# A change to a kernel

A Trainium2 kernel in raw Bass. Each change is traced through the code before it is run; then its result is given, and at the end why.

## The inputs

The reference program's inputs, by name, type and shape:

~~~text
x: float32 [1250, 512]
src: int32 [41250]
dst: int32 [41250]
edge_attr_8: float32 [41250, 8]
L0_gnn_ln_g: float32 [512]
L0_gnn_ln_b: float32 [512]
L0_gnn_Wq: float32 [512, 512]
L0_gnn_bq: float32 [512]
L0_gnn_Wk: float32 [512, 512]
L0_gnn_bk: float32 [512]
L0_gnn_Wv: float32 [512, 512]
L0_gnn_bv: float32 [512]
L0_gnn_W1: float32 [512, 512]
L0_gnn_b1: float32 [512]
L0_gnn_W2: float32 [512, 512]
L0_gnn_b2: float32 [512]
L0_mix_Wq: float32 [512, 512]
L0_mix_bq: float32 [512]
L0_mix_Wk: float32 [512, 512]
L0_mix_bk: float32 [512]
L0_mix_Wv: float32 [512, 512]
L0_mix_bv: float32 [512]
L0_mix_Wp: float32 [512, 512]
L0_mix_bp: float32 [512]
~~~

## The kernel

This version passes the check below. Parts that the changes do not touch are left out, as marked.

~~~python
import concourse.bass as bass
from concourse import mybir
from contextlib import ExitStack
F32 = mybir.dt.float32
BF16 = mybir.dt.bfloat16
I32 = mybir.dt.int32
U32 = mybir.dt.uint32
ALU = mybir.AluOpType
ACT = mybir.ActivationFunctionType
AX = mybir.AxisListType
N, D, H = 1250, 512, 8
HD = D // H
E = 41250
P = 125
NT = N // P
T = E // P
KC = D // 128
LO = 114
HI = -(-N // LO)
CAT = LO + HI
ROW = 2 + H
G = 3
SG = 15
NG = T // G
NS = T // SG
HV = HD + 1
BIG = 3.0e38
RNE = 12582912.0
RNE256 = RNE * 256
SCALE = HD ** -0.5
EPS = 1e-5
ZC = 1000
ZR = 10
ZD = N * N * H // (P * ZC * ZR)
class Count:
    def __init__(self, eng, sem):
        self.eng, self.sem, self.n, self.adds = eng, sem, 0, 0
    def inc(self, instruction):
        instruction.then_inc(self.sem, 1)
        self.n = self.n + 1
        self.adds += 1
    def link(self, instruction):
        self.inc(instruction)
        self.eng.wait_ge(self.sem, self.n)
def steps(eng, total, unroll, head=None, tail=0, chains=()):
    head = unroll if head is None else head
    passes = (total - head - tail) // unroll
    assert passes > 0 and head + passes * unroll + tail == total
    def run(step):
        for s in range(head):
            if s == head - unroll:
                at = [(c.n, c.adds) for c in chains]
            step(s, s % unroll)
        per = [c.adds - a[1] for c, a in zip(chains, at)]
        start = [(c.n, c.adds) for c in chains]
        with eng.Fori(0, passes) as i:
            for c, a, p in zip(chains, start, per):
                c.n = i * p + a[0]
            for j in range(unroll):
                step(i * unroll + (head + j), (head + j) % unroll)
            assert [c.adds - a[1] for c, a in zip(chains, start)] == per
        for c, a, p in zip(chains, start, per):
            c.n = a[0] + passes * p
        for s in range(total - tail, total):
            step(s, s % unroll)
    return run
def past(s, n):
    return s >= n if isinstance(s, int) else True
def gps_layer(nc, x, src, dst, w_edge, ln_g, ln_b, Wq, bq, Wk, bk, Wv, bv, W1, b1, W2, b2,
              mWq, mbq, mWk, mbk, mWv, mbv, mWp, mbp, out, dbg=None):
    ctx = ExitStack()
    with ctx:
        ctx.enter_context(nc.allow_non_contiguous_dma(reason="columns of biases; rows of edges"))
        def sb(name, shape, dt=F32):
            return ctx.enter_context(nc.sbuf_tensor(name, shape, dt))
        def sem(name):
            return ctx.enter_context(nc.semaphore(name))
        def dram(name, shape):
            return nc.dram_tensor(name, shape, F32).ap()
# ... lines 80 to 82 left out
        XN = sb("XN", [P, NT, D])
        V1 = sb("V1", [P, NT, H, HV])
        W = [sb(f"W{i}", [128, KC, D]) for i in range(3)]
        KQ = sb("KQ", [128, 10000])
        XR = sb("XR", [128, 15600])
        ident = sb("ident", [128, 128])
# ... lines 89 to 95 left out
        cols = sb("cols", [128, 6, KC])
        qbias = sb("qbias", [128, KC])
        minus1 = sb("minus1", [128, 1])
        eps_c = sb("eps_c", [128, 1])
# ... lines 100 to 107 left out
        sel = sb("sel", [P, G, HI])
# ... lines 109 to 111 left out
        mv = sb("mv", [P, 2])
        rstd = sb("rstd", [P, 2])
        ta = [sb(f"ta{i}", [P, D]) for i in range(2)]
        tb = [sb(f"tb{i}", [128, KC, 128]) for i in range(2)]
# ... lines 116 to 120 left out
        KT = KQ[:, 0:5000].rearrange("p (k n) -> p k n", k=KC)
        QT = KQ[:, 5000:10000].rearrange("p (k n) -> p k n", k=KC)
        QM = KT
        hist = XR[0:CAT, 0:HI * T].rearrange("p (h t) -> p h t", h=HI)
        hist_flat = XR[0:LO, 0:HI * T]
        cum = XR[0:LO, 3640:3640 + HI * T + 1]
        baseA = XR[0:CAT, 8192:8192 + HI * T // 2].bitcast(BF16).rearrange("p (h t) -> p h t", h=HI)
        baseB = XR[0:CAT, 10010:10010 + HI * T // 2].bitcast(BF16).rearrange("p (h t) -> p h t", h=HI)
        qz = [XR[:, 8200 + 1000 * i:9200 + 1000 * i].rearrange("p (k b n) -> p k b n", k=KC, b=2) for i in range(2)]
        stage = [XR[0:P, 4096 * i:4096 * i + 4096] for i in range(2)]
        rows = XR[0:P, 0:T * ROW].rearrange("p (t c) -> p t c", c=ROW)
        Z0 = T * ROW
# ... lines 133 to 143 left out
        PT = [KQ[0:P, 0:10000].rearrange("p (t o h) -> p t o h", t=NT, h=H),
              XR[0:P, 0:10000].rearrange("p (t o h) -> p t o h", t=NT, h=H)]
        def kq(i, shape):
            a = KQ[0:shape[0], 5000 + 520 * i:5000 + 520 * i + 512]
            return a
# ... lines 149 to 156 left out
        bank = [ctx.enter_context(nc.psum_tensor(f"bank{i}", [128, 512], F32)) for i in range(8)]
        s_ldE, s_ldW, s_ldx, s_ldb, s_ldwm, s_ldwp, s_ldw12, s_ldbm = (sem(n) for n in (
            "edges_loaded", "weights_loaded", "x_loaded", "biases_loaded", "mix_weights_loaded",
            "proj_loaded", "w12_loaded", "mix_biases_loaded"))
        s_ldb2 = sem("b2_loaded")
        s_const = sem("consts_ready")
        s_zero = sem("zeroed")
        s_d = sem("dve_chain")
# ... lines 165 to 175 left out
        s_catT = sem("catT_ready")
        s_eq = sem("equal_ready")
        s_rank = sem("rank_ready")
        s_bse = sem("base_gathered")
        s_pos = sem("pos_ready")
        s_xh = sem("normed")
        s_xhT = sem("normed_transposed")
        s_x2 = sem("x2T_ready")
        s_qk = sem("qkv_ready")
        s_qe = sem("q_evacuated")
        s_ve = sem("kv_evacuated")
        s_qs = sem("q_staged")
        s_sc = sem("score_bank_ready")
        s_sa = sem("score_even_evacuated")
        s_sd = sem("score_odd_evacuated")
# ... lines 191 to 233 left out
        s_sq = sem("sqrt_ready")
        s_var = sem("var_ready")
        s_out = sem("out_stored")
        block = ctx.enter_context(nc.Block())
        wv = lambda a: a.rearrange("(k p) n -> p k n", p=128)
# ... lines 239 to 251 left out
            def feed_a(g, half):
                if past(g, 2):
                    sp.wait_ge(s_Adone[half], (g + (-half)) * (8 * SG))
                sp.dma_start(payr[half][:, :, 2:ROW], w_tiles[:, bass.ds(g * SG, SG), :]).then_inc(s_feed[half], 16)
                sp.wait_ge(s_pos, (g + 1) * (SG // G))
                sp.dma_start(payr[half][:, :, 0:2], od[:, bass.ds(g * SG, SG), :]).then_inc(s_feed[half], 16)
                sp.dma_start(idxr[half][:, :], pos[:, bass.ds(g * SG, SG)]).then_inc(s_feed[half], 16)
# ... lines 259 to 268 left out
            def drain(half, g):
                sp.dma_start(score[:, bass.ds(g * SG, SG), :],
                             payr[half][:, :, :].rearrange("p t c -> p (t c)")[:, 0:SG * H].rearrange("p (t h) -> p t h", h=H)).then_inc(s_drain[half], 16)
            def feed_b(g, half):
                if past(g, 2):
                    sp.wait_ge(s_Bdone[half], (g + (-half)) * (8 * SG))
                    drain(half, g + (-2))
                sp.dma_start(idxr[half][:, :], idxB[:, bass.ds(g * SG, SG)]).then_inc(s_feedB[half], 16)
# ... lines 277 to 283 left out
            def feed_c(g, half):
                if past(g, 2):
                    sp.wait_ge(s_Cdone[half], (g + (-half)) * (8 * SG))
                sp.dma_start(payr[half][:, :, :].rearrange("p t c -> p (t c)")[:, 0:SG * H].rearrange("p (t h) -> p t h", h=H),
                             probs[:, bass.ds(g * SG, SG), :]).then_inc(s_feedC[half], 16)
                sp.dma_start(idxr[half][:, :], idxC[:, bass.ds(g * SG, SG)]).then_inc(s_feedC[half], 16)
# ... lines 290 to 293 left out
            def tail(c, half):
                if past(c, 2):
                    sp.wait_ge(s_pv, c + (-1))
                sp.dma_start(PT[half].rearrange("p t o h -> p t (o h)"), pt[:, :, bass.ds(c * (P * H), P * H)]).then_inc(s_ptl[half], 16)
                if past(c, 1):
                    sp.wait_ge(s_fin, c)
                sp.dma_start(tc[:, :], x[bass.ds(c * P, P), :]).then_inc(s_xrl, 16)
# ... lines 301 to 304 left out
        def _(pool):
            pool.memset(ident[:, :], 0.0).then_inc(s_const, 1)
            pool.memset(negtri[:, :], -2.0).then_inc(s_const, 1)
            pool.memset(tri[:, :], 1.0).then_inc(s_const, 1)
            pool.memset(zero[:, :], 0.0).then_inc(s_const, 1)
            pool.memset(ones[:, :], 1.0).then_inc(s_const, 1)
            pool.memset(minus1[:, :], -1.0).then_inc(s_const, 1)
            pool.memset(eps_c[:, :], EPS).then_inc(s_const, 1)
            pool.memset(V1[:, :, :, HD:HV], 1.0).then_inc(s_const, 1)
            pool.memset(halo[:, :, :], -1.0).then_inc(s_const, 1)
            pool.iota(iota_i[:, :], [[1, CAT]], base=0, channel_multiplier=0).then_inc(s_const, 1)
            pool.wait_ge(s_const, 10)
            pool.affine_select(out=ident[:, :], in_=ident[:, :], compare_op=ALU.not_equal, fill=1.0,
                               base=0, pattern=[[-1, 128]], channel_multiplier=1).then_inc(s_const, 1)
            pool.affine_select(out=negtri[:, :], in_=negtri[:, :], compare_op=ALU.is_ge, fill=0.0,
                               base=0, pattern=[[1, 128]], channel_multiplier=-1).then_inc(s_const, 1)
            pool.affine_select(out=tri[:, :], in_=tri[:, :], compare_op=ALU.is_gt, fill=0.0,
                               base=0, pattern=[[1, LO]], channel_multiplier=-1).then_inc(s_const, 1)
            pc = Count(pool, s_p)
            def wait_apart(semaphore, value):
                if value is not None:
                    pool.wait_ge(semaphore, value)
                if not (isinstance(pc.n, int) and pc.n == 0):
                    pool.wait_ge(s_p, pc.n)
                pc.inc(pool.tensor_tensor(out=idle[0:1, 0:1], in0=minus1[0:1, :], in1=minus1[0:1, :], op=ALU.add))
            def stream(feed, per, done, emit):
                def body(g, half):
                    wait_apart(feed[half], (g + (-half)) * (per // 2) + per)
                    emit(g, half, done[half])
                steps(pool, NS, 2, chains=(pc,))(body)
            def scatter_rows(g, half, done):
                for k in range(SG):
                    pool.indirect_dma_start(out=sorted_rows, out_offset=bass.IndirectOffsetOnAxis(ap=idxr[half][:, k:k + 1], axis=0),
                                            in_=payr[half][:, k, :], in_offset=None).then_inc(done, 16)
            stream(s_feed, 48, s_Adone, scatter_rows)
            for half in range(2):
                pool.wait_ge(s_st[half], 16 * 15)
            def gather_scores(g, half, done):
                wait_apart(s_drain[half], (g + (-half)) * 8 if past(g, 2) else None)
                ring = payr[half][:, :, :].rearrange("p t c -> p (t c)")
                for k in range(SG):
                    pool.indirect_dma_start(out=ring[:, k * H:(k + 1) * H], out_offset=None, in_=score_tab,
                                            in_offset=bass.IndirectOffsetOnAxis(ap=idxr[half][:, k:k + 1], axis=0)).then_inc(done, 16)
            stream(s_feedB, 16, s_Bdone, gather_scores)
            pool.wait_ge(s_zero, 16 * ZD)
            def insert_probs(g, half, done):
                ring = payr[half][:, :, :].rearrange("p t c -> p (t c)")
                for k in range(SG):
                    pool.indirect_dma_start(out=prob_tab, out_offset=bass.IndirectOffsetOnAxis(ap=idxr[half][:, k:k + 1], axis=0),
                                            in_=ring[:, k * H:(k + 1) * H], in_offset=None,
                                            bounds_check=N * N - 1, oob_is_err=False).then_inc(done, 16)
            stream(s_feedC, 32, s_Cdone, insert_probs)
        @block.scalar
        def _(act):
            ch = Count(act, s_a)
            act.wait_ge(s_const, 10)
            zt = prob_tab.rearrange("(p z) h -> p (z h)", p=P)
            for i in range(ZD):
                act.dma_start(zt[:, i * ZR * ZC:(i + 1) * ZR * ZC].rearrange("p (r z) -> p r z", z=ZC),
                              zero[:, :].unsqueeze(1).to_broadcast([P, ZR, ZC])).then_inc(s_zero, 16)
            def hist_evac(g, u):
                act.wait_ge(s_catH, g + 1)
                act.activation(hist[0:LO, :, bass.ds(g * G, G)].rearrange("p h t -> p t h"),
                               bank[u][0:LO, 0:G * HI].rearrange("p (t h) -> p t h", t=G), ACT.Copy).then_inc(s_hist, 1)
            act.wait_ge(s_d, 1)
            steps(act, NG, 4, head=6)(hist_evac)
            act.wait_ge(s_const, 10)
            def ranks(g, half):
                act.wait_ge(s_eq, g + 1)
                if past(g, 2):
                    act.wait_ge(s_pos, g + (-1))
                for k in range(G):
                    act.activation(relu_out[:, half * G + k, 0:P], bank[2 + half][0:P, k * 128:k * 128 + P], ACT.Relu,
                                   bias=minus1[0:P, :], accum_out=rank[half][:, k:k + 1]).then_inc(s_rank, 1)
            steps(act, NG, 2)(ranks)
            act.wait_ge(s_ldb, 16 * 7)
            ch.link(act.mul(qbias[:, :], cols[:, 2, :], SCALE))
            def qkv(t, half):
                for r in range(2):
                    act.wait_ge(s_var, t * 2 + (r + 1))
                    act.activation(rstd[:, r:r + 1], mv[:, 1:2], ACT.Sqrt, bias=eps_c[0:P, :]).then_inc(s_sq, 1)
                act.wait_ge(s_xhT, t + 1)
                if past(t, 2):
                    act.wait_ge(s_qk, t * 3 + (-3))
                for k in range(KC):
                    act.activation(tb[half][:, k, 0:P], bank[0][:, k * 128:k * 128 + P], ACT.Identity,
                                   bias=cols[:, 1, k:k + 1], scale=cols[:, 0, k:k + 1]).then_inc(s_x2, 1)
                act.wait_ge(s_qk, t * 3 + 1)
                for m in range(KC):
                    act.activation(QT[:, m, bass.ds(t * P, P)], bank[1][:, m * 128:m * 128 + P], ACT.Identity,
                                   bias=qbias[:, m:m + 1], scale=SCALE).then_inc(s_qe, 1)
            steps(act, NT, 2, chains=(ch,))(qkv)
            st = score_tab.rearrange("(o d) h -> o (d h)", d=N)
            DC = [(0, 512), (512, 512), (1024, N - 1024)]
            def scores(t, half):
                for c, (d0, dn) in enumerate(DC):
                    s = t * 3 + c
                    ring = (half * 3 + c) % 2
                    stg = stage[ring][:, 0:dn * H].rearrange("p (d h) -> p d h", h=H)
                    if past(t, 1) or c == 2:
                        act.wait_ge(s_st[ring], (t + (-half)) * 24 + 16 * ((half * 3 + c) // 2))
                    for h in range(0, H, 2):
                        act.wait_ge(s_sc, s * H + (h + 1))
                        act.activation(stg[:, :, h], bank[h][0:P, 0:dn], ACT.Copy).then_inc(s_sa, 1)
                    act.wait_ge(s_sa, s * 4 + 4)
                    act.wait_ge(s_sd, s * 4 + 4)
                    act.dma_start(st[bass.ds(t * P, P), d0 * H:(d0 + dn) * H], stage[ring][:, 0:dn * H]).then_inc(s_st[ring], 16)
            steps(act, NT, 2)(scores)
            for i, a in enumerate((mWq, mWk, mWv)):
                act.dma_start(W[i][:, :, :], wv(a)).then_inc(s_ldwm, 16)
            for i, a in enumerate((mbk, mbv, mbp)):
                act.dma_start(bias_row[i][:, :], a.partition_broadcast(P)).then_inc(s_ldbm, 16)
            def mix1(t, half):
                act.wait_ge(s_xsT, t + 1)
                if past(t, 2):
                    act.wait_ge(s_mp, t * 3 + (-3))
                act.activation(tb[half][:, :, 0:P], bank[0][:, :].rearrange("p (k n) -> p k n", k=KC)[:, :, 0:P], ACT.Copy).then_inc(s_xnT, 1)
                act.wait_ge(s_mmin, t * 2 + 1)
                act.activation(qe[:, :, 0:P], qe[:, :, 0:P], ACT.Exp).then_inc(s_mexp, 1)
                act.wait_ge(s_mmin, t * 2 + 2)
                act.activation(me, me, ACT.Exp).then_inc(s_mexp, 1)
            steps(act, NT, 2)(mix1)
            act.wait_ge(s_mp, 3 * NT)
            for i, a in enumerate((W1, W2)):
                act.dma_start(W[i][:, :, :], wv(a)).then_inc(s_ldw12, 16)
            act.dma_start(W[2][:, :, :], wv(mWp)).then_inc(s_ldwp, 16)
            def mix2(t, half):
                act.wait_ge(s_moT, t + 1)
                if past(t, 1):
                    act.wait_ge(s_my, t)
                act.activation(tb[0][:, :, 0:P], bank[4][:, :].rearrange("p (k n) -> p k n", k=KC)[:, :, 0:P], ACT.Copy).then_inc(s_moe, 1)
            steps(act, NT, 2)(mix2)
            act.wait_ge(s_mye, NT)
            act.dma_start(bias_row[0][:, :], b2.partition_broadcast(P)).then_inc(s_ldb2, 16)
            act.wait_ge(s_zm, 1)
            act.activation(zc[2], zc[2], ACT.Exp).then_inc(s_ex, 1)
            def tail(c, half):
                act.wait_ge(s_vT, c + 1)
                act.activation(tb[0][:, :, 0:P], bank[2][:, :].rearrange("p (k n) -> p k n", k=KC)[:, :, 0:P], ACT.Copy).then_inc(s_vTe, 1)
                act.wait_ge(s_y1, c + 1)
                for m in range(KC):
                    act.activation(tb[1][:, m, 0:P], bank[3][:, m * 128:m * 128 + P], ACT.Identity,
                                   bias=cols[:, 5, m:m + 1]).then_inc(s_y1e, 1)
                act.wait_ge(s_var, 2 * NT + 1 + c)
                act.activation(rstd[:, 0:1], mv[:, 1:2], ACT.Sqrt, bias=eps_c[0:P, :]).then_inc(s_sq, 1)
                act.wait_ge(s_fin, c + 1)
                act.dma_start(out[bass.ds(c * P, P), :], ta[1][:, :]).then_inc(s_out, 16)
            steps(act, NT, 2)(tail)
        @block.tensor
        def _(pe):
# ... lines 455 to 462 left out
            def histogram(g, u):
                pe.wait_ge(s_cat, g + 1)
                if past(g, 4):
                    pe.wait_ge(s_hist, g + (-3))
                for k in range(G):
                    last = mm(bank[u][0:LO, k * HI:(k + 1) * HI], cat[u][:, k, 0:LO], cat[u][:, k, LO:CAT], start=True, stop=True)
                last.then_inc(s_catH, 1)
            steps(pe, NG, 4, head=6)(histogram)
            pe.wait_ge(s_tot, 1)
            mm(bank[6][0:LO, 0:HI], tri[:, :], small[:, 0, :], start=True, stop=False)
            mm(bank[6][0:LO, 0:HI], ones[:, :], small[:, 1, :], start=False, stop=True).then_inc(s_start, 1)
            pe.wait_ge(s_base, 1)
            def transpose_cat(g, u):
                tr = bank[u % 2][0:CAT, 0:G * 64].bitcast(BF16).rearrange("p (k n) -> p k n", k=G)
                pe.wait_ge(s_cat, NG + g + 1)
                if past(g, 2):
                    pe.wait_ge(s_catT, g + (-1))
                for k in range(G):
                    last = nc.tensor.transpose(tr[:, k, 0:P], cat[u][:, k, 0:CAT], identb[0:P, 0:P])
                last.then_inc(s_trp, 1)
            def ranking(g, u):
                half = u % 2
                if past(NG - 1, g + 1) if isinstance(g, int) else True:
                    transpose_cat(g + 1, (u + 1) % 4)
                pe.wait_ge(s_catT, g + 1)
                if past(g, 2):
                    pe.wait_ge(s_rank, g * 3 + (-3))
                    pe.wait_ge(s_pos, g + (-1))
                for k in range(G):
                    eq = bank[2 + half][0:P, k * 128:k * 128 + P]
                    mm(eq, catT[half][:, k, 0:P], catT[half][:, k, 0:P], start=True, stop=False)
                    last = mm(eq, identb[0:P, 0:P], negtri[:, 0:P], start=False, stop=True)
                last.then_inc(s_eq, 1)
                for k in range(G):
                    b = bank[4 + half][0:P, k * HI:(k + 1) * HI]
                    mm(b, catT[half][:, k, 0:P], baseA[:, :, bass.ds(g * G + k, 1)], start=True, stop=False)
                    last = mm(b, catT[half][:, k, 0:P], baseB[:, :, bass.ds(g * G + k, 1)], start=False, stop=True)
                last.then_inc(s_bse, 1)
            transpose_cat(0, 0)
            steps(pe, NG, 4, head=5, tail=1)(ranking)
            pe.wait_ge(s_ldW, 48)
            def qkv(t, half):
                pe.wait_ge(s_xh, t + 1)
                if past(t, 1):
                    pe.wait_ge(s_x2, t * 4)
                for k in range(KC):
                    last = nc.tensor.transpose(bank[0][:, k * 128:k * 128 + P], ta[half][:, k * 128:(k + 1) * 128], ident[0:P, 0:P])
                last.then_inc(s_xhT, 1)
                pe.wait_ge(s_x2, t * 4 + 4)
                for j in range(2):
                    if past(t, 1):
                        pe.wait_ge((s_qe, s_ve)[j], t * (4, 5)[j])
                    for m in range(KC):
                        for k in range(KC):
                            last = mm(bank[1 + j][:, m * 128:m * 128 + P], W[j][:, k, m * 128:(m + 1) * 128], tb[half][:, k, 0:P],
                                      start=(k == 0), stop=(k == KC - 1))
                    last.then_inc(s_qk, 1)
                for k in range(KC):
                    last = mm(bank[3][0:P, :], tb[half][:, k, 0:P], W[2][:, k, :], start=(k == 0), stop=(k == KC - 1))
                last.then_inc(s_qk, 1)
            steps(pe, NT, 2)(qkv)
            DC = [(0, 512), (512, 512), (1024, N - 1024)]
            pe.wait_ge(s_qe, 4 * NT)
            pe.wait_ge(s_ve, 5 * NT)
            def scores(t, half):
                pe.wait_ge(s_qs, t + 1)
                for c, (d0, dn) in enumerate(DC):
                    s = t * 3 + c
                    for h in range(H):
                        if past(t, 1) or c > 0:
                            pe.wait_ge((s_sa, s_sd)[h % 2], s * 4 + (h // 2 - 3))
                        mm(bank[h][0:P, 0:dn], qz[half][:, h // 2, h % 2, :], KT[:, h // 2, d0:d0 + dn],
                           start=True, stop=True).then_inc(s_sc, 1)
            steps(pe, NT, 2)(scores)
            pe.wait_ge(s_ldwm, 48)
            pe.wait_ge(s_sa, 4 * 3 * NT)
            pe.wait_ge(s_sd, 4 * 3 * NT)
            def mix1(t, half):
                pe.wait_ge(s_xs, t + 1)
                if past(t, 1):
                    pe.wait_ge(s_xnT, t)
                for k in range(KC):
                    last = nc.tensor.transpose(bank[0][:, k * 128:k * 128 + P], ta[half][:, k * 128:(k + 1) * 128], ident[0:P, 0:P])
                last.then_inc(s_xsT, 1)
                pe.wait_ge(s_xnT, t + 1)
                if past(t, 1):
                    pe.wait_ge(s_mk, t)
                for m in range(KC):
                    for k in range(KC):
                        last = mm(bank[1][:, m * 128:m * 128 + P], W[0][:, k, m * 128:(m + 1) * 128], tb[half][:, k, 0:P],
                                  start=(k == 0), stop=(k == KC - 1))
                last.then_inc(s_mp, 1)
                for j in range(1, 3):
                    for k in range(KC):
                        last = mm(bank[1 + j][0:P, :], tb[half][:, k, 0:P], W[j][:, k, :], start=(k == 0), stop=(k == KC - 1))
                    last.then_inc(s_mp, 1)
                pe.wait_ge(s_mk, t + 1)
                if past(t, 1):
                    pe.wait_ge(s_kva, t)
                for k in range(KC):
                    last = mm(bank[4 + k // 2][:, (k % 2) * 2 * HV:(k % 2 + 1) * 2 * HV], km[:, k * 128:(k + 1) * 128],
                              vm[:, 2 * k:2 * k + 2, :], start=True, stop=True)
                last.then_inc(s_kv, 1)
# ... lines 566 to 627 left out
        def _(dve):
            ch = Count(dve, s_d)
            v = nc.vector
            ch.link(v.memset(XR[0:CAT, 8192:11830], 0.0))
            dve.wait_ge(s_ldE, 32)
            ch.link(v.tensor_copy(KQ[0:110, 0:750], XR[0:110, 4000:4750].bitcast(I32)))
            dve.wait_ge(s_const, 13)
            ch.link(v.tensor_copy(identb[:, :], ident[:, :]))
            v.tensor_copy(iota[:, :], iota_i[:, :]).then_inc(s_cast, 1)
# ... lines 637 to 645 left out
            ch.link(v.scalar_tensor_tensor(out=lo[:, :], in0=hi[:, :], scalar=-float(LO), in1=key, op0=ALU.mult, op1=ALU.add))
            def build_cat(g, half):
                lo_b = lo[:, bass.ds(g * G, G)].unsqueeze(2)
                hi_b = hi[:, bass.ds(g * G, G)].unsqueeze(2)
                v.tensor_tensor(cat[half][:, :, 0:LO], lo_b.to_broadcast([P, G, LO]),
                                iota[:, 0:LO].unsqueeze(1).to_broadcast([P, G, LO]), ALU.is_equal)
                v.tensor_tensor(cat[half][:, :, LO:CAT], hi_b.to_broadcast([P, G, HI]),
                                iota[:, 0:HI].unsqueeze(1).to_broadcast([P, G, HI]), ALU.is_equal).then_inc(s_cat, 1)
            def hist_cats(g, u):
                if past(g, 4):
                    dve.wait_ge(s_catH, g + (-3))
                build_cat(g, u)
            steps(dve, NG, 4, head=6)(hist_cats)
            dve.wait_ge(s_hist, NG)
            ch.link(v.memset(cum[:, 0:1], 0.0))
            ch.link(v.tensor_tensor_scan(cum[:, 1:1 + HI * T], hist_flat, zero[0:LO, 0:1].to_broadcast([LO, HI * T]), 0.0, ALU.add, ALU.add))
# ... lines 662 to 670 left out
            v.tensor_tensor(baseB[0:LO, :, :], hist[0:LO, :, :], baseA[0:LO, :, :], ALU.subtract).then_inc(s_base, 1)
            def evacuate_catT(g, u):
                dve.wait_ge(s_trp, g + 1)
                if past(g, 2):
                    dve.wait_ge(s_bse, g + (-1))
                tr = bank[u % 2][0:CAT, 0:G * 64].bitcast(BF16).rearrange("p (k n) -> p k n", k=G)
                v.tensor_copy(catT[u % 2][:, :, 0:P], tr[:, :, 0:P]).then_inc(s_catT, 1)
            def position(g, u):
                dve.wait_ge(s_bse, g + 1)
                ch.link(v.tensor_tensor(sel[:, :, :], bank[4 + u % 2][0:P, 0:G * HI].rearrange("p (k h) -> p k h", k=G),
                                        cat[u][:, :, LO:CAT], ALU.mult))
                ch.link(v.tensor_reduce(sel1[:, :], sel[:, :, :], AX.X, ALU.add))
                dve.wait_ge(s_rank, g * 3 + 3)
                v.tensor_tensor(pos[:, bass.ds(g * G, G)], sel1[:, :], rank[u % 2][:, :], ALU.add).then_inc(s_pos, 1)
            def positions(g, u):
                known = isinstance(g, int)
                if not known or g + 2 < NG:
                    build_cat(g + 2, (u + 2) % 4)
                if not known or g + 1 < NG:
                    evacuate_catT(g + 1, (u + 1) % 4)
                if past(g, 1):
                    position(g + (-1), (u - 1) % 4)
                    dve.wait_ge(s_pos, g)
            build_cat(0, 0)
            build_cat(1, 1)
            evacuate_catT(0, 0)
            steps(dve, NG, 4, head=8, tail=2, chains=(ch,))(positions)
            position(NG - 1, (NG - 1) % 4)
            def wait_apart(semaphore, value):
                dve.wait_ge(semaphore, value)
                ch.inc(v.memset(idle[0:1, 1:2], 0.0))
            def normalize(dst_ap, src_ap, var_n):
                wait_apart(s_d, ch.n)
                ch.inc(v.bn_stats(stat[:, :], src_ap))
                wait_apart(s_d, ch.n)
                v.bn_aggr(mv[:, :], stat[:, :]).then_inc(s_var, 1)
                return var_n
            def finish_norm(dst_ap, src_ap, r, sq_n):
                dve.wait_ge(s_sq, sq_n)
                ch.link(v.reciprocal(rstd[:, r:r + 1], rstd[:, r:r + 1]))
                return v.tensor_scalar(dst_ap, src_ap, mv[:, 0:1], rstd[:, r:r + 1], ALU.subtract, ALU.mult)
            dve.wait_ge(s_ldx, 16)
            dve.wait_ge(s_ldb, 16 * 7)
            def qkv(t, half):
                xt = XN[:, bass.ds(t, 1), :].rearrange("p a d -> p (a d)")
                normalize(None, xt, None)
                ch.link(finish_norm(xt, xt, 0, t * 2 + 1))
                normalize(None, xt, None)
                if past(t, 2):
                    dve.wait_ge(s_xhT, t + (-1))
                finish_norm(ta[half][:, :], xt, 1, t * 2 + 2).then_inc(s_xh, 1)
                dve.wait_ge(s_qk, t * 3 + 2)
                for m in range(KC):
                    v.tensor_scalar(KT[:, m, bass.ds(t * P, P)], bank[2][:, m * 128:m * 128 + P], cols[:, 3, m:m + 1], None, ALU.add).then_inc(s_ve, 1)
                dve.wait_ge(s_qk, t * 3 + 3)
                v.tensor_tensor(V1[:, bass.ds(t, 1), :, 0:HD].rearrange("p a h c -> p (a h) c"), bank[3][0:P, :].rearrange("p (h c) -> p h c", h=H),
                                bias_row[0][:, :].rearrange("p (h c) -> p h c", h=H), ALU.add).then_inc(s_ve, 1)
            steps(dve, NT, 2, chains=(ch,))(qkv)
            dve.wait_ge(s_bse, NG)
            ch.link(v.memset(XR[:, 8200:10200], 0.0))
            dve.wait_ge(s_qe, 4 * NT)
            dve.wait_ge(s_qk, 3 * NT)
            DC = [(0, 512), (512, 512), (1024, N - 1024)]
            def scores(t, half):
                if past(t, 2):
                    dve.wait_ge(s_sc, t * 24 + (-24))
                v.tensor_copy(qz[half][0:64, :, 0, :], QT[0:64, :, bass.ds(t * P, P)])
                v.tensor_copy(qz[half][64:128, :, 1, :], QT[64:128, :, bass.ds(t * P, P)]).then_inc(s_qs, 1)
                for c, (d0, dn) in enumerate(DC):
                    s = t * 3 + c
                    ring = (half * 3 + c) % 2
                    stg = stage[ring][:, 0:dn * H].rearrange("p (d h) -> p d h", h=H)
                    if past(t, 1) or c == 2:
                        dve.wait_ge(s_st[ring], (t + (-half)) * 24 + 16 * ((half * 3 + c) // 2))
                    for h in range(1, H, 2):
                        dve.wait_ge(s_sc, s * H + (h + 1))
                        v.tensor_copy(stg[:, :, h], bank[h][0:P, 0:dn]).then_inc(s_sd, 1)
            steps(dve, NT, 2)(scores)
            idxB = flag[4].bitcast(U32)
            dve.wait_ge(s_rows, 48)
            v.scalar_tensor_tensor(out=idxB, in0=rows[:, :, 0], scalar=float(N), in1=rows[:, :, 1], op0=ALU.mult, op1=ALU.add).then_inc(s_idxB, 1)
# ... lines 752 to 754 left out
            def mix1(t, half):
                if past(t, 2):
                    dve.wait_ge(s_xsT, t + (-1))
                v.tensor_copy(ta[half][:, :], XN[:, bass.ds(t, 1), :].rearrange("p a d -> p (a d)")).then_inc(s_xs, 1)
                dve.wait_ge(s_mp, t * 3 + 1)
                if past(t, 1):
                    dve.wait_ge(s_kv, t)
                for m in range(KC):
                    last = v.tensor_scalar(qe[:, m, 0:P], bank[1][:, m * 128:m * 128 + P], cols[:, 4, m:m + 1], 0.0, ALU.add, ALU.min)
                last.then_inc(s_mmin, 1)
                for m in range(KC):
                    last = v.tensor_scalar(qt[:, m, 0:P], bank[1][:, m * 128:m * 128 + P], cols[:, 4, m:m + 1], 0.0, ALU.add, ALU.max)
                ch.link(last)
                dve.wait_ge(s_mexp, t * 2 + 1)
                ch.link(v.tensor_tensor(QM[:, :, bass.ds(t * P, P)], qt[:, :, 0:P], qe[:, :, 0:P], ALU.add))
                dve.wait_ge(s_mp, t * 3 + 2)
                ch.link(v.tensor_tensor(mt, bank[2][0:P, :], bias_row[0][:, :], ALU.add))
                v.tensor_scalar(me, mt, 0.0, None, ALU.min).then_inc(s_mmin, 1)
                dve.wait_ge(s_mp, t * 3 + 3)
                ch.link(v.tensor_tensor(vm[:, :, 0:HD], bank[3][0:P, :].rearrange("p (h c) -> p h c", h=H),
                                        bias_row[1][:, :].rearrange("p (h c) -> p h c", h=H), ALU.add))
                dve.wait_ge(s_mexp, t * 2 + 2)
                v.scalar_tensor_tensor(out=km, in0=mt, scalar=0.0, in1=me, op0=ALU.max, op1=ALU.add).then_inc(s_mk, 1)
                dve.wait_ge(s_kv, t + 1)
                for b in range(2):
                    got = bank[4 + b][:, 0:4 * HV].rearrange("p (k b c) -> p k b c", k=2, b=2)
                    for a in range(2):
                        block_ = kv[64 * a:64 * a + 64, 2 * b:2 * b + 2, a, :]
                        last = v.tensor_tensor(block_, got[64 * a:64 * a + 64, :, a, :], block_, ALU.add)
                last.then_inc(s_kva, 1)
                dve.wait_ge(s_kva, t + 1)
# ... lines 786 to 836 left out
            def max_scan(initial):
                for h in range(H):
                    last = v.tensor_tensor_scan(fh[:, h, :], cut, zh[:, h, :], initial(h), ALU.add, ALU.max)
                ch.link(last)
# ... lines 841 to 847 left out
            def back_scan(initial):
                for h in range(H):
                    last = v.tensor_tensor_scan(mh[:, h, ::-1], same_next[:, ::-1], fh[:, h, ::-1], initial(h), ALU.mult, ALU.add)
                ch.link(last)
# ... lines 852 to 859 left out
            def sum_scan(initial):
                for h in range(H):
                    last = v.tensor_tensor_scan(sh[:, h, :], pair_prev, ph[:, h, :], initial(h), ALU.mult, ALU.add)
                ch.link(last)
# ... lines 864 to 935 left out
_INS = ['x', 'src', 'dst', 'edge_attr_8', 'L0_gnn_ln_g', 'L0_gnn_ln_b', 'L0_gnn_Wq', 'L0_gnn_bq', 'L0_gnn_Wk', 'L0_gnn_bk',
        'L0_gnn_Wv', 'L0_gnn_bv', 'L0_gnn_W1', 'L0_gnn_b1', 'L0_gnn_W2', 'L0_gnn_b2', 'L0_mix_Wq', 'L0_mix_bq',
        'L0_mix_Wk', 'L0_mix_bk', 'L0_mix_Wv', 'L0_mix_bv', 'L0_mix_Wp', 'L0_mix_bp']
_OUTS = [((N, D), 'float32')]
def kernel(**inputs):
# ... lines 941 to 946 left out
    for name in _INS:
        a = _np.ascontiguousarray(inputs[name])
        arrays[f"in_{name}_dram"] = a
        args.append(nc.dram_tensor(f"in_{name}_dram", a.shape, _mybir.dt.from_np(a.dtype), kind="ExternalInput").ap())
    for i, (shape, dtype) in enumerate(_OUTS):
        dt = _mybir.dt.from_np(_np.dtype(dtype))
        args.append(nc.dram_tensor(f"out_{i}_dram", shape, dt, kind="ExternalOutput").ap())
# ... lines 954 to 958 left out
~~~

## The check

Each version is built for the chip and then run in the instruction-level simulator with its race detector on. The run must end, and the outputs must be finite and agree with the reference within bounds. A version can fail by a data race, a semaphore race, a deadlock, NaN or inf, wrong values, a read of memory that it has not written, or a refusal by the build. The simulator fills memory that was never written with NaN and refuses most reads of bytes that still belong to an earlier tile.

## Change 1, to the kernel above

~~~diff
--- before.py
+++ after.py
@@ -23,6 +23,9 @@
 SG = 15
 NG = T // G
 NS = T // SG
+R0, R1, R2 = 10, 4, 6
+assert R0 + NT * (R1 + R2) == NG
+DC = [(0, 512), (512, 512), (1024, N - 1024)]
 HV = HD + 1
 BIG = 3.0e38
 RNE = 12582912.0
@@ -126,7 +129,7 @@
         cum = XR[0:LO, 3640:3640 + HI * T + 1]
         baseA = XR[0:CAT, 8192:8192 + HI * T // 2].bitcast(BF16).rearrange("p (h t) -> p h t", h=HI)
         baseB = XR[0:CAT, 10010:10010 + HI * T // 2].bitcast(BF16).rearrange("p (h t) -> p h t", h=HI)
-        qz = [XR[:, 8200 + 1000 * i:9200 + 1000 * i].rearrange("p (k b n) -> p k b n", k=KC, b=2) for i in range(2)]
+        qz = [XR[:, 11832 + 1000 * i:12832 + 1000 * i].rearrange("p (k b n) -> p k b n", k=KC, b=2) for i in range(2)]
         stage = [XR[0:P, 4096 * i:4096 * i + 4096] for i in range(2)]
         rows = XR[0:P, 0:T * ROW].rearrange("p (t c) -> p t c", c=ROW)
         Z0 = T * ROW
@@ -357,16 +360,14 @@
         @block.scalar
         def _(act):
             ch = Count(act, s_a)
-            act.wait_ge(s_const, 10)
             zt = prob_tab.rearrange("(p z) h -> p (z h)", p=P)
-            for i in range(ZD):
-                act.dma_start(zt[:, i * ZR * ZC:(i + 1) * ZR * ZC].rearrange("p (r z) -> p r z", z=ZC),
+            def clear_table(i):
+                act.dma_start(zt[:, bass.ds(i * (ZR * ZC), ZR * ZC)].rearrange("p (r z) -> p r z", z=ZC),
                               zero[:, :].unsqueeze(1).to_broadcast([P, ZR, ZC])).then_inc(s_zero, 16)
             def hist_evac(g, u):
                 act.wait_ge(s_catH, g + 1)
                 act.activation(hist[0:LO, :, bass.ds(g * G, G)].rearrange("p h t -> p t h"),
                                bank[u][0:LO, 0:G * HI].rearrange("p (t h) -> p t h", t=G), ACT.Copy).then_inc(s_hist, 1)
-            act.wait_ge(s_d, 1)
             steps(act, NG, 4, head=6)(hist_evac)
             act.wait_ge(s_const, 10)
             def ranks(g, half):
@@ -376,26 +377,40 @@
                 for k in range(G):
                     act.activation(relu_out[:, half * G + k, 0:P], bank[2 + half][0:P, k * 128:k * 128 + P], ACT.Relu,
                                    bias=minus1[0:P, :], accum_out=rank[half][:, k:k + 1]).then_inc(s_rank, 1)
-            steps(act, NG, 2)(ranks)
+            for g in range(R0):
+                ranks(g, g % 2)
             act.wait_ge(s_ldb, 16 * 7)
             ch.link(act.mul(qbias[:, :], cols[:, 2, :], SCALE))
+            def root(t, r):
+                act.wait_ge(s_var, t * 2 + (r + 1))
+                act.activation(rstd[:, r:r + 1], mv[:, 1:2], ACT.Sqrt, bias=eps_c[0:P, :]).then_inc(s_sq, 1)
             def qkv(t, half):
-                for r in range(2):
-                    act.wait_ge(s_var, t * 2 + (r + 1))
-                    act.activation(rstd[:, r:r + 1], mv[:, 1:2], ACT.Sqrt, bias=eps_c[0:P, :]).then_inc(s_sq, 1)
+                more = not (isinstance(t, int) and t == NT - 1)
+                g = lambda i: (t * R1 + (R0 + i), (R0 + i) % 2)
                 act.wait_ge(s_xhT, t + 1)
                 if past(t, 2):
                     act.wait_ge(s_qk, t * 3 + (-3))
                 for k in range(KC):
-                    act.activation(tb[half][:, k, 0:P], bank[0][:, k * 128:k * 128 + P], ACT.Identity,
+                    act.activation(tb[half][:, k, 0:P], bank[4][:, k * 128:k * 128 + P], ACT.Identity,
                                    bias=cols[:, 1, k:k + 1], scale=cols[:, 0, k:k + 1]).then_inc(s_x2, 1)
+                if more:
+                    root(t + 1, 0)
+                ranks(*g(0))
+                if more:
+                    root(t + 1, 1)
                 act.wait_ge(s_qk, t * 3 + 1)
                 for m in range(KC):
-                    act.activation(QT[:, m, bass.ds(t * P, P)], bank[1][:, m * 128:m * 128 + P], ACT.Identity,
+                    act.activation(QT[:, m, bass.ds(t * P, P)], bank[5][:, m * 128:m * 128 + P], ACT.Identity,
                                    bias=qbias[:, m:m + 1], scale=SCALE).then_inc(s_qe, 1)
-            steps(act, NT, 2, chains=(ch,))(qkv)
+                for i in range(1, R1):
+                    ranks(*g(i))
+            root(0, 0)
+            root(0, 1)
+            steps(act, NT, 2, tail=2, chains=(ch,))(qkv)
+            act.wait_ge(s_qk, 3 * NT)
+            for i, a in enumerate((mWq, mWk, mWv)):
+                act.dma_start(W[i][:, :, :], wv(a)).then_inc(s_ldwm, 16)
             st = score_tab.rearrange("(o d) h -> o (d h)", d=N)
-            DC = [(0, 512), (512, 512), (1024, N - 1024)]
             def scores(t, half):
                 for c, (d0, dn) in enumerate(DC):
                     s = t * 3 + c
@@ -405,13 +420,14 @@
                         act.wait_ge(s_st[ring], (t + (-half)) * 24 + 16 * ((half * 3 + c) // 2))
                     for h in range(0, H, 2):
                         act.wait_ge(s_sc, s * H + (h + 1))
-                        act.activation(stg[:, :, h], bank[h][0:P, 0:dn], ACT.Copy).then_inc(s_sa, 1)
+                        act.activation(stg[:, :, h], bank[4 + h % 4][0:P, 0:dn], ACT.Copy).then_inc(s_sa, 1)
+                        if h % 4 == 2:
+                            i = 2 * c + h // 4
+                            ranks(t * R2 + (R0 + NT * R1 + i), i % 2)
                     act.wait_ge(s_sa, s * 4 + 4)
                     act.wait_ge(s_sd, s * 4 + 4)
                     act.dma_start(st[bass.ds(t * P, P), d0 * H:(d0 + dn) * H], stage[ring][:, 0:dn * H]).then_inc(s_st[ring], 16)
-            steps(act, NT, 2)(scores)
-            for i, a in enumerate((mWq, mWk, mWv)):
-                act.dma_start(W[i][:, :, :], wv(a)).then_inc(s_ldwm, 16)
+            steps(act, NT, 2, tail=2)(scores)
             for i, a in enumerate((mbk, mbv, mbp)):
                 act.dma_start(bias_row[i][:, :], a.partition_broadcast(P)).then_inc(s_ldbm, 16)
             def mix1(t, half):
@@ -423,6 +439,7 @@
                 act.activation(qe[:, :, 0:P], qe[:, :, 0:P], ACT.Exp).then_inc(s_mexp, 1)
                 act.wait_ge(s_mmin, t * 2 + 2)
                 act.activation(me, me, ACT.Exp).then_inc(s_mexp, 1)
+                clear_table(t)
             steps(act, NT, 2)(mix1)
             act.wait_ge(s_mp, 3 * NT)
             for i, a in enumerate((W1, W2)):
@@ -476,14 +493,12 @@
                 tr = bank[u % 2][0:CAT, 0:G * 64].bitcast(BF16).rearrange("p (k n) -> p k n", k=G)
                 pe.wait_ge(s_cat, NG + g + 1)
                 if past(g, 2):
-                    pe.wait_ge(s_catT, g + (-1))
+                    pe.wait_ge(s_pos, g + (-1))
                 for k in range(G):
                     last = nc.tensor.transpose(tr[:, k, 0:P], cat[u][:, k, 0:CAT], identb[0:P, 0:P])
                 last.then_inc(s_trp, 1)
             def ranking(g, u):
                 half = u % 2
-                if past(NG - 1, g + 1) if isinstance(g, int) else True:
-                    transpose_cat(g + 1, (u + 1) % 4)
                 pe.wait_ge(s_catT, g + 1)
                 if past(g, 2):
                     pe.wait_ge(s_rank, g * 3 + (-3))
@@ -494,34 +509,41 @@
                     last = mm(eq, identb[0:P, 0:P], negtri[:, 0:P], start=False, stop=True)
                 last.then_inc(s_eq, 1)
                 for k in range(G):
-                    b = bank[4 + half][0:P, k * HI:(k + 1) * HI]
+                    b = bank[half][0:P, 256 + k * HI:256 + (k + 1) * HI]
                     mm(b, catT[half][:, k, 0:P], baseA[:, :, bass.ds(g * G + k, 1)], start=True, stop=False)
                     last = mm(b, catT[half][:, k, 0:P], baseB[:, :, bass.ds(g * G + k, 1)], start=False, stop=True)
                 last.then_inc(s_bse, 1)
+                if not isinstance(g, int) or g + 1 < NG:
+                    transpose_cat(g + 1, (u + 1) % 4)
             transpose_cat(0, 0)
-            steps(pe, NG, 4, head=5, tail=1)(ranking)
+            for g in range(R0):
+                ranking(g, g % 4)
             pe.wait_ge(s_ldW, 48)
             def qkv(t, half):
+                def rank_next(i):
+                    ranking(t * R1 + (R0 + i), (R0 + i) % 4)
                 pe.wait_ge(s_xh, t + 1)
                 if past(t, 1):
                     pe.wait_ge(s_x2, t * 4)
                 for k in range(KC):
-                    last = nc.tensor.transpose(bank[0][:, k * 128:k * 128 + P], ta[half][:, k * 128:(k + 1) * 128], ident[0:P, 0:P])
+                    last = nc.tensor.transpose(bank[4][:, k * 128:k * 128 + P], ta[half][:, k * 128:(k + 1) * 128], ident[0:P, 0:P])
                 last.then_inc(s_xhT, 1)
+                rank_next(0)
                 pe.wait_ge(s_x2, t * 4 + 4)
                 for j in range(2):
                     if past(t, 1):
                         pe.wait_ge((s_qe, s_ve)[j], t * (4, 5)[j])
                     for m in range(KC):
                         for k in range(KC):
-                            last = mm(bank[1 + j][:, m * 128:m * 128 + P], W[j][:, k, m * 128:(m + 1) * 128], tb[half][:, k, 0:P],
+                            last = mm(bank[5 + j][:, m * 128:m * 128 + P], W[j][:, k, m * 128:(m + 1) * 128], tb[half][:, k, 0:P],
                                       start=(k == 0), stop=(k == KC - 1))
                     last.then_inc(s_qk, 1)
+                    rank_next(1 + j)
                 for k in range(KC):
-                    last = mm(bank[3][0:P, :], tb[half][:, k, 0:P], W[2][:, k, :], start=(k == 0), stop=(k == KC - 1))
+                    last = mm(bank[7][0:P, :], tb[half][:, k, 0:P], W[2][:, k, :], start=(k == 0), stop=(k == KC - 1))
                 last.then_inc(s_qk, 1)
-            steps(pe, NT, 2)(qkv)
-            DC = [(0, 512), (512, 512), (1024, N - 1024)]
+                rank_next(3)
+            steps(pe, NT, 2, tail=2)(qkv)
             pe.wait_ge(s_qe, 4 * NT)
             pe.wait_ge(s_ve, 5 * NT)
             def scores(t, half):
@@ -529,11 +551,14 @@
                 for c, (d0, dn) in enumerate(DC):
                     s = t * 3 + c
                     for h in range(H):
-                        if past(t, 1) or c > 0:
-                            pe.wait_ge((s_sa, s_sd)[h % 2], s * 4 + (h // 2 - 3))
-                        mm(bank[h][0:P, 0:dn], qz[half][:, h // 2, h % 2, :], KT[:, h // 2, d0:d0 + dn],
+                        if past(t, 1) or c > 0 or h >= 4:
+                            pe.wait_ge((s_sa, s_sd)[h % 2], s * 4 + (h // 2 - 1))
+                        mm(bank[4 + h % 4][0:P, 0:dn], qz[half][:, h // 2, h % 2, :], KT[:, h // 2, d0:d0 + dn],
                            start=True, stop=True).then_inc(s_sc, 1)
-            steps(pe, NT, 2)(scores)
+                        if h % 4 == 3:
+                            i = 2 * c + h // 4
+                            ranking(t * R2 + (R0 + NT * R1 + i), (R0 + NT * R1 + R2 * half + i) % 4)
+            steps(pe, NT, 2, tail=2)(scores)
             pe.wait_ge(s_ldwm, 48)
             pe.wait_ge(s_sa, 4 * 3 * NT)
             pe.wait_ge(s_sd, 4 * 3 * NT)
@@ -628,6 +653,7 @@
         def _(dve):
             ch = Count(dve, s_d)
             v = nc.vector
+            ch.link(v.memset(XR[:, 11832:13832], 0.0))
             ch.link(v.memset(XR[0:CAT, 8192:11830], 0.0))
             dve.wait_ge(s_ldE, 32)
             ch.link(v.tensor_copy(KQ[0:110, 0:750], XR[0:110, 4000:4750].bitcast(I32)))
@@ -677,25 +703,27 @@
                 v.tensor_copy(catT[u % 2][:, :, 0:P], tr[:, :, 0:P]).then_inc(s_catT, 1)
             def position(g, u):
                 dve.wait_ge(s_bse, g + 1)
-                ch.link(v.tensor_tensor(sel[:, :, :], bank[4 + u % 2][0:P, 0:G * HI].rearrange("p (k h) -> p k h", k=G),
+                ch.link(v.tensor_tensor(sel[:, :, :], bank[u % 2][0:P, 256:256 + G * HI].rearrange("p (k h) -> p k h", k=G),
                                         cat[u][:, :, LO:CAT], ALU.mult))
                 ch.link(v.tensor_reduce(sel1[:, :], sel[:, :, :], AX.X, ALU.add))
                 dve.wait_ge(s_rank, g * 3 + 3)
                 v.tensor_tensor(pos[:, bass.ds(g * G, G)], sel1[:, :], rank[u % 2][:, :], ALU.add).then_inc(s_pos, 1)
-            def positions(g, u):
+            def positions(g, u, between=None):
                 known = isinstance(g, int)
-                if not known or g + 2 < NG:
-                    build_cat(g + 2, (u + 2) % 4)
-                if not known or g + 1 < NG:
-                    evacuate_catT(g + 1, (u + 1) % 4)
                 if past(g, 1):
                     position(g + (-1), (u - 1) % 4)
                     dve.wait_ge(s_pos, g)
+                if not known or g + 2 < NG:
+                    build_cat(g + 2, (u + 2) % 4)
+                if between:
+                    between()
+                if not known or g + 1 < NG:
+                    evacuate_catT(g + 1, (u + 1) % 4)
             build_cat(0, 0)
             build_cat(1, 1)
             evacuate_catT(0, 0)
-            steps(dve, NG, 4, head=8, tail=2, chains=(ch,))(positions)
-            position(NG - 1, (NG - 1) % 4)
+            for g in range(R0):
+                positions(g, g % 4)
             def wait_apart(semaphore, value):
                 dve.wait_ge(semaphore, value)
                 ch.inc(v.memset(idle[0:1, 1:2], 0.0))
@@ -711,41 +739,67 @@
                 return v.tensor_scalar(dst_ap, src_ap, mv[:, 0:1], rstd[:, r:r + 1], ALU.subtract, ALU.mult)
             dve.wait_ge(s_ldx, 16)
             dve.wait_ge(s_ldb, 16 * 7)
-            def qkv(t, half):
-                xt = XN[:, bass.ds(t, 1), :].rearrange("p a d -> p (a d)")
-                normalize(None, xt, None)
-                ch.link(finish_norm(xt, xt, 0, t * 2 + 1))
-                normalize(None, xt, None)
+            tile = lambda t: XN[:, bass.ds(t, 1), :].rearrange("p a d -> p (a d)")
+            def norm_first(t):
+                normalize(None, tile(t), None)
+            def norm_again(t):
+                ch.link(finish_norm(tile(t), tile(t), 0, t * 2 + 1))
+                normalize(None, tile(t), None)
+            def norm_done(t, half):
                 if past(t, 2):
                     dve.wait_ge(s_xhT, t + (-1))
-                finish_norm(ta[half][:, :], xt, 1, t * 2 + 2).then_inc(s_xh, 1)
-                dve.wait_ge(s_qk, t * 3 + 2)
-                for m in range(KC):
-                    v.tensor_scalar(KT[:, m, bass.ds(t * P, P)], bank[2][:, m * 128:m * 128 + P], cols[:, 3, m:m + 1], None, ALU.add).then_inc(s_ve, 1)
+                finish_norm(ta[half][:, :], tile(t), 1, t * 2 + 2).then_inc(s_xh, 1)
+            def qkv(t, half):
+                more = not (isinstance(t, int) and t == NT - 1)
+                g = lambda i: (t * R1 + (R0 + i), (R0 + i) % 4)
+                def second():
+                    if more:
+                        norm_again(t + 1)
+                def third():
+                    if more:
+                        norm_done(t + 1, 1 - half)
+                def k_out():
+                    dve.wait_ge(s_qk, t * 3 + 2)
+                    for m in range(KC):
+                        v.tensor_scalar(KT[:, m, bass.ds(t * P, P)], bank[6][:, m * 128:m * 128 + P], cols[:, 3, m:m + 1], None, ALU.add).then_inc(s_ve, 1)
+                if more:
+                    norm_first(t + 1)
+                positions(*g(0))
+                positions(*g(1), second)
+                positions(*g(2), third)
+                positions(*g(3), k_out)
                 dve.wait_ge(s_qk, t * 3 + 3)
-                v.tensor_tensor(V1[:, bass.ds(t, 1), :, 0:HD].rearrange("p a h c -> p (a h) c"), bank[3][0:P, :].rearrange("p (h c) -> p h c", h=H),
+                v.tensor_tensor(V1[:, bass.ds(t, 1), :, 0:HD].rearrange("p a h c -> p (a h) c"), bank[7][0:P, :].rearrange("p (h c) -> p h c", h=H),
                                 bias_row[0][:, :].rearrange("p (h c) -> p h c", h=H), ALU.add).then_inc(s_ve, 1)
-            steps(dve, NT, 2, chains=(ch,))(qkv)
-            dve.wait_ge(s_bse, NG)
-            ch.link(v.memset(XR[:, 8200:10200], 0.0))
+            norm_first(0)
+            norm_again(0)
+            norm_done(0, 0)
+            steps(dve, NT, 2, tail=2, chains=(ch,))(qkv)
             dve.wait_ge(s_qe, 4 * NT)
-            dve.wait_ge(s_qk, 3 * NT)
-            DC = [(0, 512), (512, 512), (1024, N - 1024)]
-            def scores(t, half):
+            def stage_q(t, half):
                 if past(t, 2):
                     dve.wait_ge(s_sc, t * 24 + (-24))
                 v.tensor_copy(qz[half][0:64, :, 0, :], QT[0:64, :, bass.ds(t * P, P)])
                 v.tensor_copy(qz[half][64:128, :, 1, :], QT[64:128, :, bass.ds(t * P, P)]).then_inc(s_qs, 1)
+            def scores(t, half):
                 for c, (d0, dn) in enumerate(DC):
                     s = t * 3 + c
                     ring = (half * 3 + c) % 2
                     stg = stage[ring][:, 0:dn * H].rearrange("p (d h) -> p d h", h=H)
                     if past(t, 1) or c == 2:
                         dve.wait_ge(s_st[ring], (t + (-half)) * 24 + 16 * ((half * 3 + c) // 2))
-                    for h in range(1, H, 2):
-                        dve.wait_ge(s_sc, s * H + (h + 1))
-                        v.tensor_copy(stg[:, :, h], bank[h][0:P, 0:dn]).then_inc(s_sd, 1)
-            steps(dve, NT, 2)(scores)
+                    for a in range(2):
+                        def evacuate():
+                            for h in (4 * a + 1, 4 * a + 3):
+                                dve.wait_ge(s_sc, s * H + (h + 1))
+                                v.tensor_copy(stg[:, :, h], bank[4 + h % 4][0:P, 0:dn]).then_inc(s_sd, 1)
+                        i = 2 * c + a
+                        positions(t * R2 + (R0 + NT * R1 + i), (R0 + NT * R1 + R2 * half + i) % 4, evacuate)
+                    if c == 1 and not (isinstance(t, int) and t == NT - 1):
+                        stage_q(t + 1, 1 - half)
+            stage_q(0, 0)
+            steps(dve, NT, 2, tail=2, chains=(ch,))(scores)
+            position(NG - 1, (NG - 1) % 4)
             idxB = flag[4].bitcast(U32)
             dve.wait_ge(s_rows, 48)
             v.scalar_tensor_tensor(out=idxB, in0=rows[:, :, 0], scalar=float(N), in1=rows[:, :, 1], op0=ALU.mult, op1=ALU.add).then_inc(s_idxB, 1)
~~~

### Trace

1. Hunks in order.
- Constants: `R0, R1, R2 = 10, 4, 6`; 10 + 10·10 = 110 = NG (T = 330, G = 3). `DC` becomes global.
- `qz` moves to `XR[:, 11832:13832]`.
- ACT head: the zeroing of `prob_tab` becomes `clear_table(i)`; `wait_ge(s_const, 10)` and `wait_ge(s_d, 1)` go.
- ACT `ranks`: 10 groups first, 4 per `qkv` tile, 6 per `scores` tile; `root` runs one tile ahead; banks 4 and 5; the `mWq/mWk/mWv` loads move behind `s_qk >= 30`.
- ACT `scores`: reads `bank[4 + h % 4]`. `mix1` calls `clear_table(t)`.
- PE: `transpose_cat` waits on `s_pos` and moves to the end of `ranking`; the base gather goes to `bank[half][:, 256:289]`; `qkv` uses banks 4 to 7; `scores` uses banks 4 to 7 with new waits.
- DVE: new memset of `qz`; `positions` reordered with a `between` hook; normalisation split in three; `stage_q` split off; the late memset and the waits on `s_bse`, `s_qk` go.

2. Counts. `ZD` = 1250·1250·8 / (125·1000·10) = 10 = NT, so ten `clear_table` calls give `s_zero` = 160, the value Pool waits for. `steps(…, NT, 2, tail=2)`: head 2, passes 3, tail 2. DVE `ch.adds` per pair of tiles is the same in head and body: each `positions` adds 2, as `past(g, 1)` holds for g ≥ 10, and `more` is true in both. The assert is met.

3. XR map. `hist` 0:3630, `cum` 3640:7271, `stage` 0:8192, `baseA` 8192:10007, `baseB` 10010:11825, `qz` 11832:13832, below 15600. `baseA/baseB`, now read until g = 109, overlap neither `stage` nor `qz`. The zero halves of `qz` are written by the first DVE memset under `ch.link`.

4. Removed `act.wait_ge(s_d, 1)`. It ordered `hist_evac` behind the first DVE memset. `hist_evac` waits on `s_catH`; PE raises it after `s_cat`; DVE raises `s_cat` after both linked memsets. The chain still orders them. `zero` is read by `clear_table` after the remaining `act.wait_ge(s_const, 10)`.

5. Banks 0/1 now hold both `tr` (words 0:192) and the base gather (256:289). `transpose_cat(g+1)` writes `bank[(g+1)%2]` after `s_pos >= g`: `position(g-1)` has read that bank, and `evacuate_catT(g-1)` precedes it on DVE. The gather of g writes `bank[g%2]` after `s_catT >= g+1` and `s_pos >= g-1`. `position(g)` reads after `s_bse >= g+1`, and the next write, `transpose_cat(g+2)`, waits on `s_pos >= g+1`. Each gather group is start/stop complete before a transpose clears the bank's bits. PE and DVE never share the bank.

6. `cat[(g+2)%4]` overwrite. Its last PE reader, `transpose_cat(g-2)`, is covered by DVE's earlier `s_trp >= g-1`; `position(g-2)` is finished by `dve.wait_ge(s_pos, g)`. `u` values: `(R0+i)%4` equals g%4 as R1 = 4; in `scores`, 6t mod 4 equals 6·half mod 4 (t = 3: 18 and 6 both give 2).

7. Liveness in `qkv`, t = 0. PE: T(0), ranking(10), Q, ranking(11), K, ranking(12), V, ranking(13).
- ranking(10) needs `s_catT >= 11` from DVE `positions(9)`, done; its `transpose_cat(11)` needs `s_pos >= 10`, raised in `positions(10)` right after `norm_first(1)`, with `s_rank >= 30` from the ACT prologue.
- ACT: x2, root(1,0) (`s_var >= 3`, from `norm_first(1)`), ranks(10), root(1,1) (`s_var >= 4`).
- DVE `positions(11)`: `position(10)` needs `s_rank >= 33`, given by ranks(10); `norm_again(1)` needs `s_sq >= 3`, given; raises `s_var` to 4.
- ACT then waits `s_qk >= 1`; Q follows ranking(10). ranks(11) needs ranking(11), which needs `evacuate_catT(11)`, after `norm_again`.
- `positions(13)`: `k_out` needs `s_qk >= 2`; K precedes ranking(12). `s_qk >= 3`: V follows ranking(12), whose transpose needs `s_pos >= 12`, raised before `k_out`. ranking(13) needs `s_cat` of 14, built in `positions(12)`.
No cycle. At t = 9 `s_var` and `s_sq` stop at 20, matching the tail's `2 * NT + 1 + c`.

8. `mv` and `rstd`. `norm_first(t+1)` rewrites `mv`; its ACT reader root(t,1) is covered by `s_sq >= 2t+2` in `norm_done(t)`, and `wait_apart(s_d, ch.n)` on later chain links covers the DVE reader. root(t+1,0) writes `rstd[:,0]` after `s_var >= 2t+3`, raised after the linked `finish_norm`. `bank[7]` reuse is behind `s_ve >= 5t`; `ta[1-half]` behind `s_xhT >= t`.

9. `scores` banks. Write s, h reuses the bank of h−4. h = 4: `s_sa >= 4s+1`, the copy of h = 0. h = 0: `s_sa >= 4s-1`, the copy of h = 4 of s−1 (count 4(s−1)+3). h = 2: `4s`, h = 6 of s−1. h = 7: `s_sd >= 4s+2`, h = 3. ACT reads only banks 4, 6 and DVE only 5, 7. The first writes follow `s_qe >= 40`, `s_ve >= 50`.

10. Liveness in `scores`, s = 0. PE: h0–3, ranking(50), h4–7, ranking(51). DVE `positions(50)`: `position(49)` (ranks(49) ended ACT `qkv`), copies h1, h3, `evacuate_catT(51)`. ACT: h0, h2, ranks(50), h4, h6, ranks(51), waits `s_sd >= 4`, which comes in `positions(51)` after `position(50)`, already fed by ranks(50). ranks(51) needs `s_eq` only, raised before the transpose wait. DVE's `s_st` wait at c = 2 needs ACT's store of s−2, issued earlier. `stage_q(t+1)` waits `s_sc >= 24t`, tile t−1 finished with that `qz`. Last trip: g = 109 skips transpose 110; `position(109)` closes `s_pos` at 110.

11. Moved weight loads. `W[0..2]` are overwritten after `s_qk >= 30`, raised by the last V matmul; the Trainium skill, TensorE: Matmul & The Clock Gate, states that matmuls complete in program order. PE `mix1` waits `s_ldwm >= 48`. `bias_row` loads follow ACT waits on `s_sd`, raised by DVE after its last `bias_row[0]` read was counted in `s_ve`, which PE awaited before any `s_sc`.

12. Entry to `mix1`. PE now ends `scores` with ranking(109), and ACT with ranks(109). `mix1` writes `bank[0]` after `s_xs >= 1`, which DVE raises after `position(109)`, itself behind `s_rank >= 330`. Banks 2 and 3 are written after `s_xnT`, raised by ACT after ranks(109). DVE reaches `mix1` through `s_rows >= 48`, whose producer is left out; Pool's `s_zero` wait comes only after `gather_scores`, and of what ACT, PE and DVE raise the scatter depends only on `s_pos`.

13. Load of `rows`. `rows` (0:3300) overlaps `stage[0]`; the SP lines that load it and their waits are left out, as are lines 133–143 for `flag`. The scatter now ends after the scores, later than before relative to `stage`.

14. New symbolic operand: `clear_table(t)` with `bass.ds(i * 10000, 10000)` then `rearrange`, inside `Fori`; it is a DRAM destination with a broadcast source, plain copy from ACT, each element named once. More register-held offsets now live in the `qkv` and `scores` loops and in ACT's `mix1` loop; the Trainium skill does not say how many fit.

15. Weighing. No printed line shows a race, cycle or unwritten read. The riskiest new access is the sharing of banks 0/1 between `tr` and the gather, closed by `pe.wait_ge(s_pos, g + (-1))` in `transpose_cat` and `pe.wait_ge(s_catT, g + 1)`. Residual risks are register pressure at build and the unseen SP waits. The version is expected to pass.

Verdict before the run: it passes the check (chance of passing: 66 in 100).

### Result

The version passed the check.

## Why change 1 passed

A near version failed with a data race:

~~~text
PsumBankConflict: PSUM bank conflict (core 0): Activation READ(bank2) and the earlier PE WRITE(bank2) both use PSUM bank 2, partitions 0-31, and nothing orders them: the earlier instruction is PE instruction #356 and engine Activation is only synchronized with PE instructions through #350.
Prior Instruction I-2297 :  PE Matmult out=[dt.float32@bank2_set+406:[[512, 125], [1, 11]]] in=[dt.bfloat16@XR_set+20022:[[31200, 125], [330, 11]], dt.bfloat16@catT0_set+256:[[384, 125], [1, 125]]] start_tensor_calc=False stop_tensor_calc=True tile_size=(128, 128) tile_position=(0, 0)  update:S[base_gathered]++1
[cut]
~~~

From that version to this one (the hunks that bear on the fault; 3 others are left out):

~~~diff
--- before.py
+++ after.py
@@ -494,5 +494,5 @@
                 pe.wait_ge(s_cat, NG + g + 1)
                 if past(g, 2):
-                    pe.wait_ge(s_catT, g + (-1))
+                    pe.wait_ge(s_pos, g + (-1))
                 for k in range(G):
                     last = nc.tensor.transpose(tr[:, k, 0:P], cat[u][:, k, 0:CAT], identb[0:P, 0:P])
@@ -512,8 +510,10 @@
                 last.then_inc(s_eq, 1)
                 for k in range(G):
-                    b = bank[2 + half][0:P, 384 + k * HI:384 + (k + 1) * HI]
+                    b = bank[half][0:P, 256 + k * HI:256 + (k + 1) * HI]
                     mm(b, catT[half][:, k, 0:P], baseA[:, :, bass.ds(g * G + k, 1)], start=True, stop=False)
                     last = mm(b, catT[half][:, k, 0:P], baseB[:, :, bass.ds(g * G + k, 1)], start=False, stop=True)
                 last.then_inc(s_bse, 1)
+                if not isinstance(g, int) or g + 1 < NG:
+                    transpose_cat(g + 1, (u + 1) % 4)
             transpose_cat(0, 0)
             for g in range(R0):
@@ -704,18 +704,20 @@
             def position(g, u):
                 dve.wait_ge(s_bse, g + 1)
-                ch.link(v.tensor_tensor(sel[:, :, :], bank[2 + u % 2][0:P, 384:384 + G * HI].rearrange("p (k h) -> p k h", k=G),
+                ch.link(v.tensor_tensor(sel[:, :, :], bank[u % 2][0:P, 256:256 + G * HI].rearrange("p (k h) -> p k h", k=G),
                                         cat[u][:, :, LO:CAT], ALU.mult))
                 ch.link(v.tensor_reduce(sel1[:, :], sel[:, :, :], AX.X, ALU.add))
                 dve.wait_ge(s_rank, g * 3 + 3)
                 v.tensor_tensor(pos[:, bass.ds(g * G, G)], sel1[:, :], rank[u % 2][:, :], ALU.add).then_inc(s_pos, 1)
-            def positions(g, u):
+            def positions(g, u, between=None):
                 known = isinstance(g, int)
-                if not known or g + 2 < NG:
-                    build_cat(g + 2, (u + 2) % 4)
-                if not known or g + 1 < NG:
-                    evacuate_catT(g + 1, (u + 1) % 4)
                 if past(g, 1):
                     position(g + (-1), (u - 1) % 4)
                     dve.wait_ge(s_pos, g)
+                if not known or g + 2 < NG:
+                    build_cat(g + 2, (u + 2) % 4)
+                if between:
+                    between()
+                if not known or g + 1 < NG:
+                    evacuate_catT(g + 1, (u + 1) % 4)
             build_cat(0, 0)
             build_cat(1, 1)
~~~

The tight spot is the PSUM bank of the base gather, because `qkv` and `scores` now take banks 4 to 7. The near version wrote it to `bank[2 + half][0:P, 384 + k * HI:...]`, beside `eq`. ACT's `ranks` reads that bank after `s_eq >= g + 1`, and PE raises `s_eq` before its six gather matmuls. The message fits this: `bank2_set+406` is 384 + 2·11 (k = 2), the update is `base_gathered`, and #356 lies six after #350. The unprinted Activation read is likely the `ranks` Relu.

The rule comes from the message and from the Trainium skill, PSUM — Partial Sum Buffer: two engines on one bank and quadrant must be ordered even at disjoint columns. In the original kernel the gather had `bank[4 + half]` to itself.

This version uses `bank[half][0:P, 256 + k * HI:...]`, which ACT does not read while ranking. The bank is shared with `tr`. The gather of g follows `pe.wait_ge(s_catT, g + 1)`, so DVE's copy of `tr` is finished. `position(g)` reads after `s_bse >= g + 1`. The next transpose into that bank waits on `pe.wait_ge(s_pos, g + (-1))`, where the former `s_catT` wait would not have covered `position` (not run).

On a chip. No chip run of this version is shown, and a pass in the simulator leaves that open.

The trace in hindsight. Step 5 decided it, though no step tested banks 2 and 3 against `s_eq`, where the near version broke. False steps:
- Step 7, "`evacuate_catT(11)`, after `norm_again`": it runs in `positions(10)`, before `norm_again(1)`; `evacuate_catT(12)` is the one that follows.
- Step 9, "ACT reads only banks 4, 6 and DVE only 5, 7": in `scores` ACT also reads 2 and 3 (`ranks`), and DVE also reads 0 and 1 (`positions`).
- Step 10, "ranks(51) needs `s_eq` only": it also waits `s_pos >= 50`, raised in `positions(50)`.

Steps 12 and 13 rested on left-out lines (`s_rows`, the load of `rows`). The pass settles those in the simulator, and the build settles step 14's register doubt.

To carry over. When a matmul output moves into a PSUM bank that already holds another result, list every engine that reads that bank. Check that each read waits on a semaphore raised after the last PE write to the bank, not only to its own columns, that the next PE write waits for every reader, and that two different engines that read the same bank and quadrant are ordered with each other.
